# A change to a kernel

A Trainium2 kernel in raw Bass. Each change is traced through the code before it is run; then its result is given, and at the end why.

## The inputs

From the reference program:

~~~python
kernel_name = 'mk_audio_tower_d1_tok_aud1d512_r4_2ed2b3'
~~~

The reference program's inputs, by name, type and shape:

~~~text
x: float32 [64, 5000]
L0_tok_weight: float32 [16, 5000, 128]
L0_tok_bias: float32 [16, 128]
L0_tok_mask: float32 [5000, 128]
L0_attn_W_dq: float32 [128, 64]
L0_attn_W_uq: float32 [64, 128]
L0_attn_W_qr: float32 [64, 16]
L0_attn_W_dkv: float32 [128, 85]
L0_attn_W_ukv: float32 [85, 256]
L0_attn_W_kr: float32 [128, 16]
L0_attn_W_o: float32 [128, 128]
L0_attn_q_ln_g: float32 [64]
L0_attn_q_ln_b: float32 [64]
L0_attn_kv_ln_g: float32 [85]
L0_attn_kv_ln_b: float32 [85]
L0_ffn_gate_w: float32 [64, 128]
L0_ffn_w1: float32 [64, 128, 64]
L0_ffn_w3: float32 [64, 128, 64]
L0_ffn_w2: float32 [64, 64, 128]
L0_ffn_sw1: float32 [128, 128]
L0_ffn_sw3: float32 [128, 128]
L0_ffn_sw2: float32 [128, 128]
~~~

## The kernel

This version passes the check below. Parts that the changes do not touch are left out, as marked.

~~~python
import math
from contextlib import ExitStack
from itertools import islice
import numpy as np
import concourse.bass as bass
from concourse import mybir
ALU = mybir.AluOpType
ACT = mybir.ActivationFunctionType
AX = mybir.AxisListType
F32 = mybir.dt.float32
BF16 = mybir.dt.bfloat16
U32 = mybir.dt.uint32
# ... lines 13 to 15 left out
NCH = 2 * B * (S // 2) // P
GC = G // P
GREM = G - GC * P
UC = GC // 3
UNITS = 6
RING = 2 * UNITS
NH, DH, R = 8, 16, 2
DK = DH + R
QP, KVP, RD = D // 2, 2 * D // 3, D // 8
E, H = 64, 64
SLOTS, SLOTS2 = 64, 32
NCH1 = 5
DIRECT = NCH - 2
ROWS = (E * SLOTS, E * SLOTS2)
PAIRS = E // 2
PG = 4
# ... lines 32 to 37 stand in the diff
POOL_SHARE = (3, 3)
VECTOR_SHARE = (2, 1, 1, 1, 1)
EPS = 1e-5
NEG = -3.0e38
SCALE = 1.0 / math.sqrt(DK)
FAR = 100000.0
C_ID, C_IOTA, C_COS, C_SIN, C_PAR, C_W = 0, 128, 192, 208, 224, 226
C_QKV = 2 * P
M_BEFORE, M_UPTO, M_SAME, M_W = 0, P, 2 * P, 3 * P
def EXPERTS(g):
    slots = SLOTS if g < GROUPS1 else SLOTS2
    count = PG * P // slots
    return (g if g < GROUPS1 else g - GROUPS1) * count, count, slots
def X_BANK(i):
    return (0, 3, 4, 6, 0)[i]
# ... lines 53 to 65 stand in the diff
    return HELD + (2, 2, 4)[t]
def QUARTER(t, n):
    edges = (0, HELD, SPLIT(t), 10, UC)
    return edges[n], edges[n + 1]
def MID_TILE(g):
    return g % 2 + (0 if g < GROUPS1 else 2)
def shape_constants():
    c = np.zeros((P, C_W), np.float32)
    c[:, C_ID:C_ID + P] = np.eye(P)
    c[:, C_IOTA:C_IOTA + E] = np.arange(E)
    c[:, C_COS:C_COS + S] = np.cos(np.arange(S))
    c[:, C_SIN:C_SIN + S] = np.sin(np.arange(S))
    c[:, C_PAR:C_PAR + 2] = np.arange(P)[:, None] // SLOTS == np.arange(2)[None]
# ... lines 79 to 86 left out
def tower_kernel(nc, x, tok_w, tok_b, tok_mask, W_dq, W_uq, W_qr, W_dkv, W_ukv, W_kr, W_o,
                 q_ln_g, q_ln_b, kv_ln_g, kv_ln_b, gate_w, w1, w3, w2, sw1, sw3, sw2, consts, masks, out):
    with ExitStack() as ctx:
# ... lines 90 to 93 left out
        xs_dram, ys_dram = ([nc.dram_tensor(f"expert_{name}_{r + 1}", (ROWS[r], D), F32, kind="Internal").ap()
# ... lines 95 to 145 left out
        g_idx = sb("gather_index", [P, NCH, 2], U32)
# ... lines 147 to 149 left out
        xs = ring_view(0, sum(ROWS) * D // P).rearrange("p (i d) -> p i d", d=D)
        ys = ring_view(6144, sum(ROWS) * D // P).rearrange("p (i d) -> p i d", d=D)
        yg = ring_view(12288, 2 * NCH * D).rearrange("p (i d) -> p i d", d=D)
# ... lines 153 to 189 left out
        s_xs = [sem(f"xs_in{i}") for i in range(GROUPS // 2)]
# ... lines 191 to 200 left out
        s_xn, s_xnT, s_xnTs, s_proj = sem("xn"), sem("xn_transposed"), sem("xnT_copied"), sem("projected")
        s_qkn, s_qkT, s_qkTs, s_qkv, s_kv = (sem("qk_normed"), sem("qk_transposed"), sem("qkT_copied"), sem("qkv"),
                                             sem("qkv_copied"))
        s_prod, s_v = sem("keys_times_query"), sem("values")
        s_sc, s_p, s_o, s_oT, s_oTs, s_att = (sem("scores"), sem("probs"), sem("heads"), sem("o_transposed"),
                                              sem("oT_copied"), sem("attended"))
        s_xf, s_xfT, s_xfTs, s_gate = sem("xf"), sem("xf_transposed"), sem("xfT_copied"), sem("gate_logits")
        s_sel, s_rank, s_slot, s_scat = (sem("selected"), sem("ranked"), sem("slots"),
                                                  [sem("scattered_1"), sem("scattered_2")])
        s_top, s_exp, s_gidx = sem("top2"), sem("top2_exp"), sem("gather_slots")
        s_sh1, s_ssil, s_shs, s_sh2, s_shared = (sem("shared_up"), sem("shared_silu"), sem("shared_mid"),
                                                 sem("shared_down"), sem("shared_added"))
        s_t1, s_xsT, s_m1, s_sil, s_hm, s_t2, s_hT, s_m2, s_ys = (
            sem("xs_transposed"), sem("xsT_copied"), sem("up"), sem("silu"), sem("mid"), sem("mid_transposed"),
            sem("midT_copied"), sem("down"), sem("y_copied"))
        s_hmz = sem("mid_zeroed")
        s_yout = [sem("y_out_1"), sem("y_out_2")]
        s_yg = [sem(f"y_gathered{j}") for j in range(NCH)]
# ... lines 219 to 235 left out
        def _(sp):
# ... lines 237 to 273 left out
            def load_slots(r, i):
                t = 8 * i - (PG * GROUPS1 if r else 0)
                sp.dma_start(xs[:, 8 * i:8 * i + 8, :],
                             xs_dram[r][P * t:P * (t + 8), :].rearrange("(i p) d -> p i d", p=P)).then_inc(s_xs[i], 16)
            def store_group(g):
                r, t = (0, PG * g) if g < GROUPS1 else (1, PG * (g - GROUPS1))
                sp.wait_ge(s_ys, g + 1)
                sp.dma_start(ys_dram[r][P * t:P * (t + PG), :].rearrange("(i p) d -> p i d", p=P),
                             ys[:, PG * g:PG * g + PG, :]).then_inc(s_yout[r], 16)
            sp.wait_ge(s_tok, 3 * (NCH - 1))
            sp.wait_ge(s_scat[0], 16 * 2 * NCH1)
            for i in range(GROUPS1 // 2):
# ... lines 286 to 291 left out
            for g in range(GROUPS1):
                store_group(g)
            sp.wait_ge(s_scat[1], 16 * 2 * (NCH - NCH1))
            for i in range(GROUPS1 // 2, GROUPS // 2):
                load_slots(1, i)
            for g in range(GROUPS1, GROUPS):
# ... lines 298 to 307 left out
            with sp.If(full == 1):
                sp.wait_ge(s_yout[0], 16 * GROUPS1)
# ... lines 310 to 315 left out
        def _(pool):
# ... lines 317 to 336 left out
            def root_qk(j):
                root(s_var_qk, j + 1, 1, 3, s_rstd_qk)
            def root_h2(j):
                root(s_var_h2, j + 1, 3, 4, s_rstd_h2)
            def scatter(j):
                if j == 0:
                    pool.wait_ge(s_zero[0], 32)
                if j == NCH1:
                    pool.wait_ge(s_zero[1], 16)
                pool.wait_ge(s_slot, j + 1)
                for k in range(2):
                    pool.indirect_dma_start(
                        out=xs_dram[j // NCH1], out_offset=bass.IndirectOffsetOnAxis(ap=s_idx[:, j, k:k + 1], axis=0),
                        in_=xf[:, j, :], in_offset=None, bounds_check=ROWS[j // NCH1] - 1, oob_is_err=False).then_inc(s_scat[j // NCH1], 16)
            for c in range(NCH):
# ... lines 352 to 355 left out
                if b >= 0:
                    root_qk(b)
                mask_pieces(POOL_SHARE[1])
                if c >= 1:
                    root_h(c - 1)
                if d >= 0:
                    scatter(d)
            def mid(g):
                pool.wait_ge(s_sil, g + 1)
                if g >= 2:
                    pool.wait_ge(s_t2, g - 1)
                pool.tensor_tensor(hm[g % 2].rearrange("p i (a h) -> p i a h", a=2),
                                   sil[g % 2].rearrange("p i (a h) -> p i a h", a=1).to_broadcast([P, PG, 2, H]),
                                   gt[g % 2].rearrange("p i (a h) -> p i a h", a=2), ALU.mult).then_inc(s_hm, 1)
            pool.wait_ge(s_held, 4)
            pool.wait_ge(s_masked, 6)
# ... lines 372 to 383 stand in the diff
            root_h2(NCH - 2)
            mid(4)
# ... lines 386 to 403 stand in the diff
            def hold_mask(t):
                act.wait_ge(s_mask[t], 16)
                act.copy(bank[MASK_BANK(t)][:], mask[:, t * UC * D:(t * UC + HELD) * D]).then_inc(s_held, 1)
            hold_mask(0)
            hold_mask(1)
            for i in range(5):
                act.wait_ge(s_xTp, i + 1)
                w = min(8, GC - 8 * i) * B
                act.copy(xT[:, 512 * i:512 * i + w], bank[X_BANK(i)][:, 0:w]).then_inc(s_xTs, 1)
            act.wait_ge(s_onesx, 1)
            act.copy(xrem[0:GREM, :], bank[X_BANK(4)][0:GREM, 448:512]).then_inc(s_xTs, 1)
            hold_mask(2)
# ... lines 416 to 428 left out
            def norm_h(j):
                act.wait_ge(s_rstd_h, j + 1)
                if j >= 1:
                    act.wait_ge(s_qkT, j)
                norm(xn, hres[:, j, :], 0).then_inc(s_xn, 1)
            def norm_xf(j):
                act.wait_ge(s_rstd_h2, j + 1)
                norm(xf[:, j, :], hres[:, j, :], 1).then_inc(s_xf, 1)
            def copy_xnT(j):
                act.wait_ge(s_xnT, j + 1)
                act.copy(xnT[:], bank[3][:, 0:P]).then_inc(s_xnTs, 1)
# ... lines 440 to 464 left out
            def copy_oT(j):
                act.wait_ge(s_oT, j + 1)
                act.copy(oT[:], bank[A_BANK(j)][:, 0:P]).then_inc(s_oTs, 1)
            def copy_xfT(j):
                act.wait_ge(s_xfT, j + 1)
                act.copy(xfT[:, P * j:P * j + P], bank[A_BANK(j)][:, 256:384]).then_inc(s_xfTs, 1)
            for c in range(NCH):
# ... lines 472 to 480 left out
                if c == 2:
                    act.wait_ge(s_wTp, 1)
                    act.copy(woT[:], bank[6][:, 0:D]).then_inc(s_wT, 1)
                    act.copy(gwT[:], bank[6][:, D:D + E]).then_inc(s_wT, 1)
                if a >= 0:
                    keep_h(a)
                if d >= 0:
                    copy_oT(d)
                if b >= 0:
                    copy_xnT(b)
                if d >= 0:
                    norm_xf(d)
# ... lines 493 to 500 stand in the diff
                if g >= 2:
                    act.wait_ge(s_m1, g - 1)
                act.copy(xsT[g % 2], bank[T_BANK(g)][:]).then_inc(s_xsT, 1)
            def silu(g):
                act.wait_ge(s_m1, g + 1)
                if g >= 2:
                    act.wait_ge(s_hm, g - 1)
                both = bank[U_BANK(g)][:].rearrange("p (i f) -> p i f", f=2 * H)
                if g < GROUPS1:
                    for par in range(2):
                        act.activation(gt[g % 2][:, :, H * par:H * par + H], both[:, :, H:2 * H], ACT.Identity,
                                       scale=cst[:, C_PAR + par:C_PAR + par + 1])
                act.activation(sil[g % 2], both[:, :, 0:H], ACT.Silu).then_inc(s_sil, 1)
            def copy_midT(g):
                act.wait_ge(s_t2, g + 1)
                if g >= 2:
                    act.wait_ge(s_m2, g - 1)
                act.copy(hT[g % 2], bank[M_BANK(g)][:]).then_inc(s_hT, 1)
            def copy_y(g):
                act.wait_ge(s_m2, g + 1)
                act.copy(ys[:, PG * g:PG * g + PG, :], bank[Y_BANK(g)][:].rearrange("p (i d) -> p i d", d=D)).then_inc(s_ys, 1)
            def silu_shared(i):
                act.wait_ge(s_sh1, i + 1)
                if i == 1:
                    act.wait_ge(s_shs, 1)
                act.activation(ssil, bank[1][:], ACT.Silu).then_inc(s_ssil, 1)
            def score_exp(first, last):
                act.wait_ge(s_top, last)
# ... lines 529 to 589 stand in the diff
                if g < GROUPS:
                    silu(g)
                if g + 2 < GROUPS:
                    copy_xsT(g + 2)
                if GROUPS1 < g <= GROUPS:
# ... lines 595 to 600 stand in the diff
            with act.If(full == 1):
                with act.Fori(0, PAIRS) as i:
                    for j in range(NCH):
                        act.wait_ge(s_f1, i * NCH + (j + 1))
                        act.activation(f_sil, bank[0][:, 0:4 * H].rearrange("p (a f) -> p a f", a=2)[:, :, 0:H],
                                       ACT.Silu).then_inc(s_fsil, 1)
                        act.wait_ge(s_ft, i * NCH + (j + 1))
                        act.copy(f_midT, bank[1][:, 0:P]).then_inc(s_fT, 1)
        @block.tensor
        def _(pe):
            pe.wait_ge(s_cst, 16)
            pe.wait_ge(s_x, 16)
# ... lines 613 to 620 left out
            def sum_genes(j, n):
# ... lines 622 to 626 left out
                elif n % 4 == 2:
# ... lines 628 to 643 left out
            def turn_xn(j):
                pe.wait_ge(s_xn, j + 1)
                if j >= 1:
                    pe.wait_ge(s_kv, 2 * j)
                if 1 <= j <= DIRECT:
                    pe.wait_ge(s_prod, j)
                pe.transpose(bank[3][:, 0:P], xn, ident).then_inc(s_xnT, 1)
            def project(j):
                pe.wait_ge(s_xnTs, j + 1)
                pe.matmul(bank[3][:, C_QKV:C_QKV + QP + KVP], xnT[:], wproj[:], start=True, stop=True).then_inc(s_proj, 1)
            def turn_qk(j):
                pe.wait_ge(s_qkn, j + 1)
                pe.transpose(bank[3][0:QP, 0:P], qkn[:, 0:QP], ident)
                pe.transpose(bank[3][0:KVP, P:2 * P], qkn[:, QP:], ident).then_inc(s_qkT, 1)
            def qkv(j):
# ... lines 659 to 667 left out
                                  start=True, stop=True)
                for par in range(2):
                    for hf in range(2):
                        last = pe.matmul(bank[3][64 * hf:64 * hf + 64, D * par:D * par + D],
                                         ckvT[0:KVP, 64 * par:64 * par + 64], wukv[0:KVP, 0:D], start=True, stop=True)
                last.then_inc(s_qkv, 1)
            def values(j):
                pe.wait_ge(s_kv, 2 * j + 1)
                for par in range(2):
                    for hf in range(2):
                        last = pe.matmul(bank[3][64 * hf:64 * hf + 64, D * par:D * par + D],
                                         ckvT[0:KVP, 64 * par:64 * par + 64], wukv[0:KVP, D:2 * D], start=True, stop=True)
# ... lines 680 to 686 stand in the diff
                pe.wait_ge(s_oTs, j + 1)
                pe.matmul(bank[A_BANK(j)][:, P:P + D], oT[:], woT[:], start=True, stop=True).then_inc(s_att, 1)
            def turn_xf(j):
                pe.wait_ge(s_xf, j + 1)
                pe.transpose(bank[A_BANK(j)][:, 256:384], xf[:, j, :], ident).then_inc(s_xfT, 1)
            def gate(j):
                pe.wait_ge(s_xfTs, j + 1)
                pe.matmul(bank[A_BANK(j)][:, 384:384 + E], xfT[:, P * j:P * j + P], gwT[:], start=True, stop=True).then_inc(s_gate, 1)
            def rank_tokens(j):
                pe.wait_ge(s_sel, j + 1)
                pe.wait_ge(s_top, j + 1)
                first = 0 if j < NCH1 else NCH1
                last = pe.matmul(bank[A_BANK(j)][:, 448:448 + E], ltri[:], msel[:, j], start=True, stop=(j == first))
                for i in range(first, j):
                    last = pe.matmul(bank[A_BANK(j)][:, 448:448 + E], ones[:], msel[:, i], start=False, stop=(i == j - 1))
                last.then_inc(s_rank, 1)
            for c in range(NCH):
# ... lines 704 to 716 left out
                if project_b:
                    turn_xn(b)
                sum_genes(c, 0)
                if attend_d:
                    attend(d)
                if project_b:
                    project(b)
                for n in range(1, 4):
                    sum_genes(c, n)
                if attend_d:
                    turn_xf(d)
                if project_b:
                    turn_qk(b)
                sum_genes(c, 4)
                if attend_d:
                    gate(d)
                if project_b:
                    qkv(b)
                if attend_d:
                    rank_tokens(d)
                sum_genes(c, 5)
                if project_b:
# ... lines 739 to 744 stand in the diff
                if g >= 1:
                    pe.wait_ge(s_xsT, g if g <= GROUPS1 else g - 1)
                for i in range(PG):
                    last = pe.transpose(bank[T_BANK(g)][:, i * P:(i + 1) * P], xs[:, PG * g + i, :], ident)
                last.then_inc(s_t1, 1)
            def up(g):
                first, count, slots = EXPERTS(g)
                pe.wait_ge(s_xsT, g + 1)
# ... lines 753 to 760 stand in the diff
                    last = pe.matmul(bank[U_BANK(g)][row:row + slots, tile * P:(tile + 1) * P],
                                     xsT[g % 2][:, l * slots:(l + 1) * slots],
                                     w13[:, first + l].rearrange("p a h -> p (a h)"), start=True, stop=True)
                last.then_inc(s_m1, 1)
            def turn_mid(g):
                pe.wait_ge(s_hm, g + 1)
                if g >= 1:
                    pe.wait_ge(s_hT, g if g <= GROUPS1 else g - 1)
                if g == GROUPS1:
                    pe.wait_ge(s_kv, 2 * NCH)
                for i in range(PG):
                    last = pe.transpose(bank[M_BANK(g)][:, i * P:(i + 1) * P], hm[MID_TILE(g)][:, i, :], ident)
                last.then_inc(s_t2, 1)
            def down(g):
                first, count, slots = EXPERTS(g)
                pe.wait_ge(s_hT, g + 1)
# ... lines 777 to 783 stand in the diff
                    pe.wait_ge(s_flag, 1)
                for n in range(count // 2):
                    row, tile = 2 * n * slots % P, 2 * n * slots // P
                    last = pe.matmul(bank[Y_BANK(g)][row:row + 2 * slots, tile * D:(tile + 1) * D],
                                     hT[g % 2][:, 2 * n * slots:2 * (n + 1) * slots], w2p[:, first // 2 + n, :],
                                     start=True, stop=True)
                last.then_inc(s_m2, 1)
# ... lines 791 to 868 stand in the diff
            last.then_inc(s_total, 1)
            turn_xs(GROUPS1)
            turn_xs(GROUPS1 + 1)
            for g in range(GROUPS1, GROUPS + 2):
                if g < GROUPS:
                    up(g)
                if GROUPS1 < g <= GROUPS:
                    turn_mid(g - 1)
                if g >= GROUPS1 + 2:
# ... lines 878 to 883 stand in the diff
                pe.wait_ge(s_ys, GROUPS)
                for j in range(NCH):
                    if j >= 1:
                        pe.wait_ge(s_fgate, j)
                    for i in range(NCH):
                        m = M_UPTO if i < j else M_SAME if i == j else M_BEFORE
                        last = pe.matmul(bank[6][:, 0:E], m_bf[:, m:m + P], sel_bf[:, i, :], start=(i == 0), stop=(i == NCH - 1))
                    last.then_inc(s_fpos, 1)
                with pe.Fori(0, PAIRS) as i:
                    for j in range(NCH):
                        pe.wait_ge(s_facc, i * NCH + (j + 1))
                        pe.matmul(bank[0][:, 0:4 * H], xfT[:, P * j:P * j + P],
                                  w13[:].rearrange("p e a h -> p (e a h)")[:, bass.ds(i * (4 * H), 4 * H)],
# ... lines 897 to 900 left out
                        pe.matmul(bank[2][:, 0:D], f_midT, w2p[:].rearrange("p i d -> p (i d)")[:, bass.ds(i * D, D)],
                                  start=True, stop=True).then_inc(s_f2, 1)
        @block.vector
        def _(dve):
# ... lines 905 to 935 left out
            def mask_pieces(n):
                for j, t, held in islice(pieces, n):
# ... lines 938 to 945 left out
                    elif j == 0:
# ... lines 947 to 972 left out
                    main, turned = query, query_rope
                else:
                    main, turned = qcat[:, :, 0:DH], qcat[:, :, DH:DK]
                mark(dve.tensor_tensor(pr[:, :, :, 0:DH], keys[:, :, :, 0:DH], over_keys(main, n), ALU.mult))
                dve.tensor_tensor(pr[:, :, :, DH:DK], keys[:, :, :, DH:DK], over_keys(turned, n), ALU.mult).then_inc(s_prod, 1)
                dve.wait_ge(s_prod, j + 1)
                marked()
                then(dve.tensor_reduce(raw(j), prod[:, 0:n * f].rearrange("p (s d) -> p s d", d=DK), AX.X, ALU.add))
                then(dve.memset(raw(j)[0:64, (n - 1) * NH:n * NH], NEG))
            def less_max(j):
                n = 2 * j + 2
                sv = raw(j).rearrange("p (s h) -> p s h", h=NH)
# ... lines 985 to 991 stand in the diff
                pv = raw(j).rearrange("p (s h) -> p s h", h=NH)
                mark(dve.tensor_reduce(mx[:, 1, :], pv.rearrange("p s h -> p h s"), AX.X, ALU.add))
                pr = prod[:, 0:n * D].rearrange("p (f d) -> p f d", d=DH)
# ... lines 995 to 1003 stand in the diff
                aggregate(0, 1, s_var_h)
            def stats_qk(j):
                dve.wait_ge(s_proj, j + 1)
                mark(dve.bn_stats(stats[:, 1, :], bank[3][:, C_QKV:C_QKV + QP]))
                mark(dve.bn_stats(stats[:, 2, :], bank[3][:, C_QKV + QP:C_QKV + QP + KVP]))
                marked()
                aggregate(1, 3, s_var_qk)
            def norm_qk(j):
                dve.wait_ge(s_rstd_qk, j + 1)
                norm(qkn[:, 0:QP], bank[3][:, C_QKV:C_QKV + QP], 1)
                norm(qkn[:, QP:], bank[3][:, C_QKV + QP:C_QKV + QP + KVP], 2).then_inc(s_qkn, 1)
            def add_attended(j):
                dve.wait_ge(s_att, j + 1)
                then(dve.tensor_tensor(hres[:, j, :], hres[:, j, :], bank[A_BANK(j)][:, P:P + D], ALU.add))
                then(dve.bn_stats(stats[:, 3, :], hres[:, j, :]))
                aggregate(3, 4, s_var_h2)
            def choose(j):
                dve.wait_ge(s_gate, j + 1)
                logits = bank[A_BANK(j)][:, 384:384 + E]
                then(dve.max(top[:, j, :], logits))
                dve.tensor_scalar(msel[:, j], logits, top[:, j, 1:2], None, ALU.is_ge).then_inc(s_sel, 1)
                dve.max_index(topi[:, j, :], top[:, j, :], logits).then_inc(s_top, 1)
            def place(j):
                dve.wait_ge(s_rank, j + 1)
                dve.wait_ge(s_top, j + 1)
                for k in range(2):
                    mark(dve.scalar_tensor_tensor(rjunk[:, k], iota, topi[:, j, k:k + 1], bank[A_BANK(j)][:, 448:448 + E],
                                                  ALU.is_equal, ALU.mult, accum_out=rank[:, k:k + 1]))
                marked()
                slots = float(SLOTS if j < NCH1 else SLOTS2)
                for k in range(2):
                    mark(dve.tensor_scalar(slot[:, j, k:k + 1], topi[:, j, k:k + 1], slots, rank[:, k:k + 1], ALU.mult, ALU.add))
                mark(dve.tensor_scalar(far(j), rank[:], slots, FAR, ALU.is_ge, ALU.mult))
                marked()
                dve.tensor_tensor(s_idx[:, j, :], slot[:, j, :], far(j), ALU.add).then_inc(s_slot, 1)
            def gather_slots(r, first, last):
                dve.tensor_scalar(g_idx[:, first:last], slot[:, first:last], float(ROWS[r] - 1), None, ALU.min).then_inc(s_gidx, 1)
            mask_pieces(LEAD)
            for c in range(NCH):
                a, b, d = c - 1, c - 2, c - 3
                mask_pieces(VECTOR_SHARE[0])
                if d >= 0:
                    add_attended(d)
                if b >= 0:
                    stats_qk(b)
                if c == 1:
                    turn_rope()
                mask_pieces(VECTOR_SHARE[1])
                if b >= 0:
                    norm_qk(b)
                mask_pieces(VECTOR_SHARE[2])
                if d >= 0:
                    choose(d)
                mask_pieces(VECTOR_SHARE[3])
                if d >= 0:
                    place(d)
                if a >= 0:
                    stats_h(a)
                if b >= 0:
                    scores(b)
# ... lines 1064 to 1070 stand in the diff
                    dve.wait_ge(s_mrem, 16)
                    dve.tensor_tensor(wrem[0:GREM], wrem[0:GREM],
                                      mrem[0:GREM, :].rearrange("p (a n) -> p a n", a=1).to_broadcast([GREM, S, D]),
                                      ALU.mult).then_inc(s_remm, 1)
            def shared_mid(i):
                dve.wait_ge(s_ssil, i + 1)
                dve.tensor_tensor(shs, ssil, bank[5][:], ALU.mult).then_inc(s_shs, 1)
            def add_shared(i):
                dve.wait_ge(s_sh2, i + 1)
                hv = hres[:, 4 * i:4 * i + 4, :].rearrange("p j d -> p (j d)")
                dve.tensor_tensor(hv, hv, bank[7][:], ALU.add).then_inc(s_shared, 1)
            def mid(g):
                slots = EXPERTS(g)[2]
                dve.wait_ge(s_sil, g + 1)
                dve.wait_ge(s_t2, g - 1)
                for r in range(P // slots):
                    rows, half = slice(slots * r, slots * (r + 1)), r % 2 * H
                    last = dve.tensor_tensor(hm[MID_TILE(g)][rows, :, half:half + H], sil[g % 2][rows],
                                             bank[U_BANK(g)][rows].rearrange("p (i f) -> p i f", f=2 * H)[:, :, H:2 * H], ALU.mult)
                last.then_inc(s_hm, 1)
            def weights(first, last):
                n = slice(first, last)
                dve.wait_ge(s_exp, 1 if first == 0 else 2)
                then(dve.tensor_scalar(ew[:, 1, n], ew[:, 0, n], 1.0, None, ALU.add))
                then(dve.reciprocal(ew[:, 2, n], ew[:, 1, n]))
                then(dve.scalar_tensor_tensor(ew[:, 0, n, 0], ew[:, 2, n, 0], 1e-20, ew[:, 2, n, 1], ALU.add, ALU.add))
                then(dve.reciprocal(ew[:, 0, n, 1], ew[:, 0, n, 0]))
                for i in range(2):
                    mark(dve.scalar_tensor_tensor(wts[:, n, i], ew[:, 2, n, i], ROUTE_SCALE, ew[:, 0, n, 1], ALU.mult, ALU.mult))
# ... lines 1100 to 1139 stand in the diff
            marked()
            then(dve.scalar_tensor_tensor(flag[:, 0:1], flag[:, 1:2], float(SLOTS // SLOTS2), flag[:, 0:1], ALU.mult, ALU.max))
# ... lines 1142 to 1153 stand in the diff
                dve.wait_ge(s_fm, 16)
                mark(dve.tensor_copy(m_bf, m_in))
                for j in range(NCH):
                    then(dve.tensor_scalar(pick, iota, topi[:, j, 0:1], None, ALU.is_equal))
                    dve.scalar_tensor_tensor(sel_bf[:, j, :], iota, topi[:, j, 1:2], pick, ALU.is_equal, ALU.add).then_inc(s_fsel, 1)
                    dve.wait_ge(s_fsel, j + 1)
                for j in range(NCH):
                    if j >= 1:
                        dve.wait_ge(s_fgate, j)
                    then(dve.scalar_tensor_tensor(pick, iota, topi[:, j, 0:1], wts[:, j, 0:1].to_broadcast([P, E]),
                                                  ALU.is_equal, ALU.mult))
                    mark(dve.scalar_tensor_tensor(gates[:, j, :], iota, topi[:, j, 1:2], wts[:, j, 1:2].to_broadcast([P, E]),
                                                  ALU.is_equal, ALU.mult))
# ... lines 1167 to 1173 left out
                with dve.Fori(0, PAIRS) as i:
                    for j in range(NCH):
# ... lines 1176 to 1180 left out
                        gj = gates[:, j, bass.ds(i * 2, 2)].rearrange("p (a b) -> p a b", b=1)
# ... lines 1182 to 1210 left out
~~~

## The check

Each version is built for the chip and then run in the instruction-level simulator with its race detector on. The run must end, and the outputs must be finite and agree with the reference within bounds. A version can fail by a data race, a semaphore race, a deadlock, NaN or inf, wrong values, a read of memory that it has not written, or a refusal by the build. The simulator fills memory that was never written with NaN and refuses most reads of bytes that still belong to an earlier tile.

## Change 1, to the kernel above

~~~diff
--- before.py
+++ after.py
@@ -32,6 +32,7 @@
 GROUPS1, GROUPS = ROWS[0] // (PG * P), sum(ROWS) // (PG * P)
 ROUTE_SCALE = 2.5
 CAP = 256
+GATHERED_EARLY = 3
 WREM = 16
 LEAD = 3
 HELD = 4
@@ -53,13 +54,13 @@
 def T_BANK(g):
     return 2 if g < GROUPS1 else (0, 2)[g % 2]
 def U_BANK(g):
-    return (1, 5)[g % 2]
+    return 1 if g < GROUPS1 else (1, 5)[g % 2]
 def M_BANK(g):
     return 4 if g < GROUPS1 else (3, 4)[g % 2]
 def Y_BANK(g):
     return 7 if g < GROUPS1 else (7, 6)[g % 2]
 def A_BANK(j):
-    return 0 if j == NCH - 2 else 6
+    return {NCH - 2: 0, NCH - 1: 5}.get(j, 6)
 def MASK_BANK(t):
     return (5, 7, 2)[t]
 def SPLIT(t):
@@ -372,12 +373,11 @@
             pool.wait_ge(s_pmask, UNITS * NCH)
             for i in range(2):
                 pool.memset(hm[2 + i], 0.0).then_inc(s_hmz, 1)
+            root_qk(NCH - 2)
             root_h(NCH - 1)
-            root_qk(NCH - 2)
+            root_qk(NCH - 1)
+            mid(0)
             root_h2(NCH - 3)
-            mid(0)
-            root_qk(NCH - 1)
-            scatter(NCH - 3)
             mid(1)
             mid(2)
             mid(3)
@@ -386,18 +386,27 @@
             mid(5)
             mid(6)
             root_h2(NCH - 1)
+            scatter(NCH - 3)
             mid(7)
             scatter(NCH - 2)
             scatter(NCH - 1)
-            for r in range(2):
-                pool.wait_ge(s_gidx, r + 1)
-                pool.wait_ge(s_yout[r], 16 * (GROUPS1 if r == 0 else GROUPS - GROUPS1))
-                for j in range(NCH1) if r == 0 else range(NCH1, NCH):
-                    for k in range(2):
-                        pool.indirect_dma_start(
-                            out=yg[:, 2 * j + k, :], out_offset=None, in_=ys_dram[r],
-                            in_offset=bass.IndirectOffsetOnAxis(ap=g_idx[:, j, k:k + 1], axis=0),
-                            bounds_check=ROWS[r] - 1, oob_is_err=False).then_inc(s_yg[j], 16)
+            def gather(j):
+                r = j // NCH1
+                for k in range(2):
+                    pool.indirect_dma_start(
+                        out=yg[:, 2 * j + k, :], out_offset=None, in_=ys_dram[r],
+                        in_offset=bass.IndirectOffsetOnAxis(ap=g_idx[:, j, k:k + 1], axis=0),
+                        bounds_check=ROWS[r] - 1, oob_is_err=False).then_inc(s_yg[j], 16)
+            pool.wait_ge(s_gidx, 2)
+            pool.wait_ge(s_yout[0], 16 * GROUPS1)
+            for j in range(GATHERED_EARLY):
+                gather(j)
+            pool.wait_ge(s_ys, GROUPS)
+            for j in range(GATHERED_EARLY, NCH1):
+                gather(j)
+            pool.wait_ge(s_yout[1], 16 * (GROUPS - GROUPS1))
+            for j in range(NCH1, NCH):
+                gather(j)
         @block.scalar
         def _(act):
             act.dma_start(cst[:], consts).then_inc(s_cst, 16)
@@ -493,8 +502,12 @@
                     copy_xfT(d)
                 if b >= 0:
                     copy_qkv(b)
+                if c == NCH - 1:
+                    norm_h(a)
+                    copy_xnT(a)
+                if b >= 0:
                     probs(b)
-                if a >= 0:
+                if 0 <= a < NCH - 2:
                     norm_h(a)
             def copy_xsT(g):
                 act.wait_ge(s_t1, g + 1)
@@ -529,61 +542,59 @@
                 act.activation(ew[:, 0, first:last], top[:, first:last, 0:2], ACT.Exp, scale=-1.0).then_inc(s_exp, 1)
             j, k, l = NCH - 3, NCH - 2, NCH - 1
             keep_h(l)
-            copy_xnT(k)
-            copy_oT(j)
             score_exp(0, NCH1)
-            norm_xf(j)
             turned_qk(k)
-            copy_xfT(j)
             norm_h(l)
             copy_xsT(0)
             heads_k(k)
+            copy_oT(j)
             heads_v(k)
             copy_xsT(1)
             copy_xnT(l)
             silu(0)
             copy_xsT(2)
+            silu(1)
             probs(k)
-            copy_midT(0)
             copy_xsT(3)
             turned_qk(l)
-            silu(1)
+            norm_xf(j)
+            copy_midT(0)
+            copy_xfT(j)
             heads_k(l)
             heads_v(l)
+            copy_y(0)
+            copy_midT(1)
+            copy_oT(k)
             silu(2)
-            copy_oT(k)
-            copy_midT(1)
-            copy_y(0)
             copy_xsT(4)
             silu(3)
+            copy_y(1)
             copy_midT(2)
-            copy_y(1)
             copy_xsT(5)
             probs(l)
+            silu(4)
+            copy_y(2)
+            copy_midT(3)
             norm_xf(k)
-            copy_midT(3)
-            copy_y(2)
             copy_xsT(6)
+            silu(5)
             copy_xfT(k)
-            silu(4)
+            copy_y(3)
             copy_midT(4)
-            copy_y(3)
             copy_xsT(7)
-            silu(5)
+            silu(6)
+            copy_y(4)
             copy_midT(5)
-            copy_y(4)
-            silu(6)
             copy_oT(l)
+            silu(7)
+            copy_y(5)
             copy_midT(6)
-            copy_y(5)
             norm_xf(l)
             copy_xfT(l)
-            silu(7)
+            copy_y(6)
             copy_midT(7)
-            copy_y(6)
             copy_y(7)
             silu_shared(0)
-            silu_shared(1)
             copy_xsT(GROUPS1)
             copy_xsT(GROUPS1 + 1)
             for g in range(GROUPS1, GROUPS + 2):
@@ -595,6 +606,7 @@
                     copy_midT(g - 1)
                 if g >= GROUPS1 + 2:
                     copy_y(g - 2)
+            silu_shared(1)
             score_exp(NCH1, NCH)
             act.wait_ge(s_flag, 1)
             full = act.value_load(flag_i[0:1, 0:1], min_val=0, max_val=1)
@@ -680,7 +692,7 @@
                 last.then_inc(s_v, 1)
             def turn_o(j):
                 pe.wait_ge(s_o, j + 1)
-                if 1 <= j < NCH - 1:
+                if 1 <= j < NCH - 2:
                     pe.wait_ge(s_slot, j)
                 pe.transpose(bank[A_BANK(j)][:, 0:P], o[:], ident).then_inc(s_oT, 1)
             def attend(j):
@@ -739,6 +751,10 @@
                     values(b)
                 for n in range(6, 12):
                     sum_genes(c, n)
+                    if c == NCH - 1 and n == 10:
+                        turn_xn(c - 1)
+                if c == NCH - 1:
+                    project(c - 1)
             def turn_xs(g):
                 if g % 2 == 0:
                     pe.wait_ge(s_xs[g // 2], 16)
@@ -753,8 +769,10 @@
                 if g == 0:
                     pe.wait_ge(s_w13, 32)
                 if g == GROUPS1:
-                    pe.wait_ge(s_shs, 2)
-                if g >= 2:
+                    pe.wait_ge(s_shs, 1)
+                if 1 <= g < GROUPS1:
+                    pe.wait_ge(s_sil, g)
+                elif g >= 2:
                     pe.wait_ge(s_hm, g - 1)
                 for l in range(count):
                     row, tile = l * slots % P, l * slots // P
@@ -777,7 +795,7 @@
                 if g == 0:
                     pe.wait_ge(s_w2, 16 * 4)
                 if g == GROUPS1:
-                    pe.wait_ge(s_shared, 2)
+                    pe.wait_ge(s_shared, 1)
                 if g >= 1:
                     pe.wait_ge(s_ys, g if g <= GROUPS1 else g - 1)
                 if g == GROUPS1 + 1:
@@ -791,78 +809,74 @@
             def shared(i):
                 if i == 0:
                     pe.wait_ge(s_sw, 48)
-                    pe.wait_ge(s_ys, GROUPS1)
+                    pe.wait_ge(s_slot, NCH)
                 else:
-                    pe.wait_ge(s_shs, 1)
-                    pe.wait_ge(s_shared, 1)
+                    pe.wait_ge(s_hm, GROUPS)
                 for a in range(2):
                     last = pe.matmul(bank[(1, 5)[a]][:], sw13[:, a, :], xfT[:, 512 * i:512 * i + 512], start=True, stop=True)
                 last.then_inc(s_sh1, 1)
                 pe.wait_ge(s_shs, i + 1)
+                pe.wait_ge(s_ys, GROUPS1 if i == 0 else GROUPS - 1)
                 for c in range(4):
                     last = pe.matmul(bank[7][:, c * D:(c + 1) * D], shs[:, c * P:(c + 1) * P], sw2s, start=True, stop=True)
                 last.then_inc(s_sh2, 1)
             j, k, l = NCH - 3, NCH - 2, NCH - 1
-            turn_xn(k)
-            project(k)
+            turn_qk(k)
+            qkv(k)
+            turn_xs(0)
             turn_o(j)
-            attend(j)
-            turn_qk(k)
-            turn_xf(j)
-            turn_xs(0)
-            gate(j)
-            qkv(k)
-            rank_tokens(j)
             values(k)
             turn_xs(1)
+            attend(j)
             turn_xn(l)
             up(0)
             project(l)
             turn_xs(2)
             up(1)
-            turn_mid(0)
             turn_xs(3)
             turn_qk(l)
+            turn_mid(0)
+            qkv(l)
+            turn_xf(j)
+            down(0)
+            values(l)
+            turn_mid(1)
+            gate(j)
             up(2)
-            qkv(l)
-            turn_mid(1)
-            values(l)
-            down(0)
             turn_xs(4)
             turn_o(k)
+            down(1)
+            attend(k)
             up(3)
-            attend(k)
             turn_mid(2)
-            down(1)
             turn_xs(5)
+            rank_tokens(j)
             up(4)
+            down(2)
             turn_mid(3)
-            down(2)
             turn_xs(6)
             turn_xf(k)
             up(5)
             gate(k)
+            down(3)
             turn_mid(4)
-            down(3)
             turn_xs(7)
             up(6)
+            down(4)
             turn_mid(5)
-            down(4)
             turn_o(l)
+            up(7)
             attend(l)
             rank_tokens(k)
-            up(7)
+            down(5)
             turn_mid(6)
-            down(5)
             turn_xf(l)
+            down(6)
             gate(l)
             turn_mid(7)
-            down(6)
             rank_tokens(l)
             down(7)
             shared(0)
-            shared(1)
-            pe.wait_ge(s_slot, NCH)
             for r, js in enumerate((range(NCH1), range(NCH1, NCH))):
                 for j in js:
                     last = pe.matmul(bank[6][:, E * r:E * r + E], ones[:], msel[:, j], start=(j == js[0]), stop=(j == js[-1]))
@@ -878,6 +892,7 @@
                     down(g - 2)
                 if g + 2 < GROUPS:
                     turn_xs(g + 2)
+            shared(1)
             full = pe.value_load(flag_i[0:1, 0:1], min_val=0, max_val=1)
             with pe.If(full == 1):
                 pe.wait_ge(s_fsel, NCH)
@@ -985,7 +1000,7 @@
                 then(dve.tensor_reduce(mx[:, 0, :], sv.rearrange("p s h -> p h s"), AX.X, ALU.max))
                 dve.tensor_tensor(sc[:, 0:n * NH].rearrange("p (s h) -> p s h", h=NH), sv,
                                   mx[:, 0:1, :].to_broadcast([P, n, NH]), ALU.subtract).then_inc(s_sc, 1)
-            def heads(j):
+            def weigh_values(j):
                 n = 2 * j + 2
                 dve.wait_ge(s_p, j + 1)
                 dve.wait_ge(s_kv, 2 * j + 2)
@@ -995,9 +1010,14 @@
                 then(dve.tensor_tensor(pr, vcat[:, 0:n, :].rearrange("p s (h d) -> p (s h) d", d=DH),
                                        raw(j).rearrange("p (f a) -> p f a", a=1).to_broadcast([P, n * NH, DH]), ALU.mult))
                 mark(dve.reciprocal(mx[:, 2, :], mx[:, 1, :]))
+            def sum_heads(j):
+                n = 2 * j + 2
                 then(dve.tensor_reduce(o_raw(j), prod[:, 0:n * D].rearrange("p (s f) -> p f s", f=D), AX.X, ALU.add))
                 dve.tensor_tensor(o[:].rearrange("p (h d) -> p h d", d=DH), o_raw(j).rearrange("p (h d) -> p h d", d=DH),
                                   mx[:, 2, :].rearrange("p (h a) -> p h a", a=1).to_broadcast([P, NH, DH]), ALU.mult).then_inc(s_o, 1)
+            def heads(j):
+                weigh_values(j)
+                sum_heads(j)
             def stats_h(j):
                 dve.wait_ge(s_hres, j + 1)
                 then(dve.bn_stats(stats[:, 0, :], hres[:, j, :]))
@@ -1064,7 +1084,7 @@
                 mask_pieces(VECTOR_SHARE[4])
                 if b >= 0:
                     less_max(b)
-                if b >= 0:
+                if b >= 0 and c < NCH - 1:
                     heads(b)
                 if c == 0:
                     dve.wait_ge(s_rem, 32)
@@ -1100,40 +1120,38 @@
                 marked()
             def combine(j):
                 dve.wait_ge(s_yg[j], 32)
-                if j == 0:
-                    dve.wait_ge(s_shared, 2)
+                dve.wait_ge(s_shared, j // 4 + 1)
                 then(dve.scalar_tensor_tensor(fin[:, j, :], yg[:, 2 * j, :], wts[:, j, 0:1], hres[:, j, :], ALU.mult, ALU.add))
                 dve.scalar_tensor_tensor(fin[:, j, :], yg[:, 2 * j + 1, :], wts[:, j, 1:2], fin[:, j, :],
                                          ALU.mult, ALU.add).then_inc(s_fin, 1)
             j, k, l = NCH - 3, NCH - 2, NCH - 1
-            dve.wait_ge(s_xn, l)
+            stats_qk(k)
+            weigh_values(j)
+            norm_qk(k)
             stats_h(l)
-            stats_qk(k)
-            add_attended(j)
-            norm_qk(k)
-            gather_slots(0, 0, NCH1)
-            weights(0, NCH1)
-            choose(j)
+            sum_heads(j)
             scores(k)
             less_max(k)
             stats_qk(l)
-            place(j)
+            add_attended(j)
             norm_qk(l)
             heads(k)
             scores(l)
             less_max(l)
+            choose(j)
             add_attended(k)
             heads(l)
+            place(j)
             choose(k)
+            add_attended(l)
             place(k)
-            add_attended(l)
+            gather_slots(0, 0, NCH1)
             choose(l)
+            weights(0, NCH1)
             place(l)
             gather_slots(1, NCH1, NCH)
             shared_mid(0)
             add_shared(0)
-            shared_mid(1)
-            add_shared(1)
             dve.wait_ge(s_total, 1)
             for r in range(2):
                 mark(dve.tensor_reduce(flag[:, r:r + 1], bank[6][:, E * r:E * r + E], AX.X, ALU.max))
@@ -1142,12 +1160,14 @@
             dve.tensor_scalar(flag_i[:], flag[:, 0:1], float(SLOTS), None, ALU.is_gt).then_inc(s_flag, 1)
             dve.wait_ge(s_hmz, 2)
             dve.wait_ge(s_hm, GROUPS1)
-            combine(0)
             for g in range(GROUPS1, GROUPS):
                 mid(g)
-                combine(1 + g - GROUPS1)
+                if g - GROUPS1 < GATHERED_EARLY:
+                    combine(g - GROUPS1)
+            shared_mid(1)
+            add_shared(1)
             weights(NCH1, NCH)
-            for j in range(NCH1, NCH):
+            for j in range(GATHERED_EARLY, NCH):
                 combine(j)
             full = dve.value_load(flag_i[0:1, 0:1], min_val=0, max_val=1)
             with dve.If(full == 1):
~~~

### Trace

1. Hunks in order.
 - GATHERED_EARLY = 3.
 - U_BANK is 1 for g < GROUPS1; A_BANK is 0, 5 or 6.
 - Pool tail: roots, mids and scatter(5) reordered; gathers split, with waits on s_gidx, s_yout and s_ys.
 - ACT: at c == 7 norm_h(6) and copy_xnT(6) come before probs(5); tail reordered; silu_shared(1) late.
 - PE: turn_o wait range shortened; turn_xn(6) and project(6) move into c == 7; up waits on s_sil; down and shared waits changed; tail reordered; shared(1) late.
 - DVE: heads split, heads(5) split in the tail, the s_xn wait dropped, shared_mid(1) and the combines moved.

2. Sizes. `xT[:, 512 * i...]` with w = 8·B gives B = 64, and the two 512-column halves of xfT give NCH = 8. Thus j, k, l = 5, 6, 7; ROWS = (4096, 2048); GROUPS1 = 8; GROUPS = 12.

3. Does turn_xn(6) inside c == 7 destroy live data in bank 3? It waits s_xn >= 7, s_kv >= 12 and, as 6 <= DIRECT = 6, s_prod >= 6. Those are the copies of chunk 5 and scores(5), so its readers have ended. project(6) waits s_xnTs >= 7. The reads of xn and xnT for chunk 5 precede s_xnT = 7 on PE, whose matmuls complete in program order by the Trainium skill's page on TensorE.

4. Can that early step hang? norm_h(6) needs root_h(6) in the Pool loop, then stats_h(6) on DVE, then keep_h(6), which ACT issues earlier in c = 7. turn_xn(6) needs scores(5), issued by DVE in c = 7 before less_max(5); none needs probs(5). probs(5) then needs less_max(5), which does not need PE's project(6). No cycle. The range `0 <= a < NCH - 2` covers 0..5, c == 7 covers 6 and the tail 7: each norm_h runs once.

5. The removed `dve.wait_ge(s_xn, l)`: can stats_h(7) overwrite the mean norm_h(6) reads? stats_qk(6) comes earlier on DVE and waits s_proj >= 7, hence s_xnTs >= 7, hence copy_xnT(6), issued after norm_h(6) on ACT. Still ordered. root_h(7) follows s_var_h = 8 and inherits that.

6. The h2 slot: add_attended(6) rewrites what norm_xf(5) reads. It waits s_att 7, which needs copy_oT(6), and ACT lists norm_xf(5) before that. add_attended(7) likewise sits behind copy_oT(7), after norm_xf(6).

7. The split heads(5): weigh_values ends with `mark(dve.reciprocal(...))`, and sum_heads starts with `then(...)` before mx[:, 2] is read. norm_qk(6) and stats_h(7) between them touch qkn and stats, not prod or mx. scores(6) writes prod only after sum_heads(5). Buffer o: heads(6) follows add_attended(5), so turn_o(5) has read it; heads(7) follows add_attended(6). The definitions of raw, o_raw and far are left out; no printed line shows an alias that the new order breaks.

8. U_BANK = 1 for all eight groups. up(1) waits s_sil >= 1, up(4) s_sil >= 4, up(7) s_sil >= 7. In silu both reads of the bank (two gt activations and the Silu) come before the increment, on a strict FIFO queue. Pool's mid reads only SBUF sil and gt, and silu(g) waits s_hm >= g - 1 before reusing them. up(8) waits s_shs >= 1, past the silu_shared(0) and shared_mid(0) reads. up(9) on bank 5 waits s_hm >= 8 behind that; up(10) waits s_hm >= 9 and up(11) >= 10. Ordered.

9. A_BANK(7) = 5: held mask 0 is read by DVE pieces in the loop; turn_o(7) waits s_o >= 8, later on DVE. shared(0) writes bank 5 after s_slot >= 8, so place(7) has ended. turn_o(6) drops its s_slot wait, but A_BANK(6) = 0 differs from A_BANK(5) = 6; turn_o(5) keeps s_slot >= 5. turn_xs(8) on bank 0 stands behind s_slot >= 8, as does the count matmul on bank 6.

10. Tail run by hand for a hang. First: norm_qk(6) → turn_qk(6) → qkv(6) → heads_k(6) → values(6); stats_h(7) → root_h(7) → norm_h(7) → turn_xn(7) with s_kv 14. Next: project(7) → stats_qk(7), root_qk(7), norm_qk(7) → turn_qk(7); mid(0) with s_sil 1, then root_h2(5) → norm_xf(5) → turn_xf(5). Middle: up(3) needs silu(2), before which ACT has copy_midT(1) and copy_oT(6), fed by turn_mid(1) and turn_o(6), both earlier on PE. rank_tokens(5) needs choose(5), after less_max(7), which needs heads_k(7), done. up(5) needs s_sil 5 and xsT 6; norm_xf(6) needs root_h2(6), after mid(3).

11. End of the tail: up(7) needs s_sil 7 and xsT 8, both before copy_oT(7). attend(7) → add_attended(7) → root_h2(7), after mid(6); turn_mid(6) needs s_hm 7, already there. scatter(5) needs place(5), earlier on DVE. mid(7) → turn_mid(7); rank_tokens(7) needs choose(7), after place(6), fed by rank_tokens(6). No cycle.

12. Late shared(1): it waits s_hm >= 12, hence mid(11) and s_sil 12, so banks 1 and 5 are free. Bank 7 was last copied by copy_y(10), s_ys 11 = GROUPS - 1, and the wait is that. silu_shared(1) and shared_mid(1) both come after group work on their queues. For i = 0 the wait is s_ys 8, covering down(7); down(8) waits s_shared >= 1.

13. Gathers: combine(0..2) lie between mid(8), mid(9), mid(10) and need gathers 0..2, which need s_gidx 2 and s_yout[0] 128; SP stores groups 0..7 before any second-round load. The Pool wait s_ys >= 12 needs mid(11), which needs only combines 0..2. Could that close a loop? No, since the other combines follow all mids. s_shared >= j // 4 + 1 gives 1 for j < 4 and 2 for 4..7, matching hres halves. Each s_yg[j] gets 32 from two DMAs and is awaited at its full count, as the Trainium skill's DMA page asks.

14. Weighing: no fault on the printed lines. The riskiest new access is turn_xn(6) in bank 3 during c == 7, closed by `pe.wait_ge(s_prod, j)` with the s_kv wait. The remaining doubt is the unseen aliasing of o_raw and far. A pass is expected.

Verdict before the run: it passes the check (chance of passing: 80 in 100).

### Result

The version passed the check. It also gave the right result on a Trainium2 chip.

## Why change 1 passed

A near version deadlocked:

~~~text
DeadlockException: Deadlock detected!
simulate(): machine quiescent with 13 timeline(s) still parked — deadlock:
  Core 0: DVE waits for PE, PE waits for DVE.
  The program has branches, so an instruction said to be still to come may never run.
  Core 0: DVE is stuck at I-3248 (TensorTensor, kernel.py:1037): attended (Sem171) is 6 and must be >= 7. PE I-2139 (Matmult, kernel.py:700) would add 1, but comes 6 instructions after I-2131, where PE is stuck; 1 more instruction would add to it.
[cut]
~~~

From that version to this one:

~~~diff
--- before.py
+++ after.py
@@ -693,5 +693,5 @@
             def turn_o(j):
                 pe.wait_ge(s_o, j + 1)
-                if 1 <= j < NCH - 1:
+                if 1 <= j < NCH - 2:
                     pe.wait_ge(s_slot, j)
                 pe.transpose(bank[A_BANK(j)][:, 0:P], o[:], ident).then_inc(s_oT, 1)
~~~

The easiest place to break is chunk 6's attention output. In the new DVE tail `add_attended(k)` comes before `place(j)`, with k = 6 and j = 5. On PE, `turn_o(k)` and `attend(k)` come before `rank_tokens(j)`. The guard `if 1 <= j < NCH - 2:` covers 1 to 5, so `turn_o(6)` does not wait on s_slot.

With `NCH - 1` it would wait for s_slot >= 6, which only `place(5)` supplies. DVE reaches `place(5)` only after `add_attended(6)`, which needs s_att >= 7, and `attend(6)` is queued behind `turn_o(6)`. The near run shows this: "attended (Sem171) is 6 and must be >= 7", with PE's missing Matmult 6 instructions past where PE is stuck. The message does not name PE's wait; it is likely s_slot.

Dropping the wait is sound by bank. `{NCH - 2: 0, NCH - 1: 5}.get(j, 6)` puts chunk 6 in bank 0 while chunk 5's gate and rank columns stay in bank 6. `turn_o(5)` still waits s_slot >= 5 before it reuses bank 6. The deciding rule comes from the code: a wait must not need an increment that its own queue holds back. The message confirms it.

The trace in hindsight. The forecast was right. Step 9 comes nearest: it notes that `turn_o(6)` drops its s_slot wait and that bank 0 differs from bank 6, which closes the memory risk. The trace never says that keeping the wait would hang. Step 10 says `rank_tokens(5)` needs `choose(5)`, but does not set `add_attended(6)` before `place(5)`. Step 14 ranks `turn_xn(6)` in bank 3 as riskiest, away from this place. Steps 7 and 14 rest on the left-out `raw`, `o_raw` and `far`, and step 7 also on the unprinted `mark` and `then`; the pass settles those doubts for the simulator's check, and the chip run gave the right result.

To carry over. When engine queues are reordered, take each guarded semaphore wait at its last covered index and check that its producer does not now sit behind work that this wait blocks. Before such a wait is dropped, check that the accesses it guarded no longer meet, as here where the two chunks use different PSUM banks, or that other waits still order them.
